# A change to a kernel

A Trainium2 kernel in raw Bass. Each change is traced through the code before it is run; then its result is given, and at the end why.

## The inputs

From the reference program:

~~~python
kernel_name = 'mk_vit_tower_d1_tok_img768_r4_8bcfc3'
~~~

The reference program's inputs, by name, type and shape:

~~~text
x: float32 [64, 3, 224, 224]
L0_tok_W: float32 [768, 192]
L0_tok_b: float32 [192]
L0_tok_pos_table: float32 [197, 192]
L0_tok_class_token: float32 [1, 1, 192]
L0_attn_w_qkv: float32 [576, 192]
L0_attn_b_qkv: float32 [576]
L0_attn_w_proj: float32 [192, 192]
L0_attn_b_proj: float32 [192]
L0_ffn_w1: float32 [192, 96]
L0_ffn_b1: float32 [96]
L0_ffn_w2: float32 [96, 8]
L0_ffn_b2: float32 [8]
L0_ffn_down_w: float32 [8, 192, 256]
L0_ffn_down_b: float32 [8, 256]
L0_ffn_up_w: float32 [8, 256, 192]
L0_ffn_gamma: float32 [192]
L0_ffn_beta: float32 [192]
~~~

## The kernel

This version passes the check below. Parts that the changes do not touch are left out, as marked.

~~~python
from contextlib import ExitStack
import numpy as np
import concourse.bass as bass
from concourse import mybir
F32 = mybir.dt.float32
BF16 = mybir.dt.bfloat16
F16 = mybir.dt.float16
I32 = mybir.dt.int32
U32 = mybir.dt.uint32
ALU = mybir.AluOpType
ACT = mybir.ActivationFunctionType
AXL = mybir.AxisListType
# ... lines 13 to 36 left out
NBLK = TOK // BLK
TAIL = TOK % 128
ZW = D + 4
TROWS = 256
REGION = (NBLK + 1) * BLK + TROWS
ZROWS = EXP * REGION + TROWS
# ... lines 43 to 47 left out
WSCALE = 64.0
# ... lines 49 to 61 left out
def need(eng, sem, value):
    if isinstance(value, int) and value <= 0:
        return
    eng.wait_ge(sem, value)
def need_apart(eng, sem, value, tick):
    need(eng, sem, value)
    if not isinstance(value, int):
        eng.sem_inc(tick, 1)
def repeat(eng, n, body, first=1):
    for i in range(first):
        body(i, False)
    with eng.Fori(first, n - 1) as i:
# ... lines 74 to 118 left out
def turn_maxima(nc, p, bank, values, n, sem):
    nc.tensor.transpose(bank[0:n, 0:128], values, p.idf[:]).then_inc(sem, 1)
def spread_maxima(nc, p, bank, n, sem):
    nc.tensor.matmul(bank[:, 128:128 + n], p.ones3[0:n, :], p.diag[0:n, 0:n], start=True, stop=True).then_inc(sem, 1)
def reduce_maxima(dve, p, bank, n, link, row):
    link(dve.tensor_reduce(p.col(row, 0, n), bank[0:n, 0:128], op=ALU.max, axis=AXL.X))
    link(dve.tensor_scalar(p.diag[0:n, 0:n], p.idf[0:n, 0:n], p.col(row, 0, n), None, ALU.mult))
# ... lines 126 to 132 left out
class Program:
    def __init__(self, nc, ctx, ins, out):
        self.nc, self.ins, self.out = nc, ins, out
        self.ctx = ctx
        self.early, self.earlier = ExitStack(), []
        f = F32
        sb = self.sb
# ... lines 140 to 144 left out
        self.idf = sb("ident_f32", [128, 128], f)
# ... lines 146 to 154 left out
    def sb(self, name, shape, dt, ctx=None):
        return (ctx or self.ctx).enter_context(self.nc.sbuf_tensor(name, shape, dt))
    def ps(self, name, shape, dt, ctx):
        return ctx.enter_context(self.nc.psum_tensor(name, shape, dt))
    def sems(self, ctx, prefix, names):
        sems = [ctx.enter_context(self.nc.semaphore(f"{prefix}_{n}")) for n in names.split()]
        if ctx is self.early:
            self.earlier += sems
        return sems
    def far(self, ctx, name, shape, dt):
        return ctx.enter_context(self.nc.sbuf_tensor(name, shape, dt, side="right"))
# ... lines 166 to 170 left out
def embed(p):
    nc, I = p.nc, p.ins
    with ExitStack() as c:
# ... lines 174 to 184 left out
        (w_in, pos_in, id_s, pos_s, xs_ready, tp_done, xt_ready, mm_done, h_ready, st_done, ag_done, g_done,
         h_out, cls_out, tick_v, tick_p) = p.sems(p.early, "a", "w_in pos_in id_s pos_s xs_ready tp_done xt_ready mm_done h_ready st_done "
                                  "ag_done g_done h_out cls_out tick_v tick_p")
        x_in = p.sems(p.early, "a", "x_in0 x_in1")
        x = I["x"].rearrange("b c (hp r) w -> b hp c (r w)", r=PATCH)
        h_dst = p.hD[:, 1:, :].rearrange("b (hp wp) d -> b hp (wp d)", hp=SIDE)
        with nc.Block() as block:
# ... lines 192 to 212 left out
            def _(act):
                act.dma_start(w_tok[:], I["L0_tok_W"].rearrange("(k f) d -> f k d", f=128)).then_inc(w_in, 16)
# ... lines 215 to 234 left out
            def _(pool):
                pool.memset(p.idf[:], 0.0).then_inc(id_s, 1)
                pool.wait_ge(id_s, 1)
                pool.affine_select(out=p.idf[:], in_=p.idf[:], compare_op=ALU.not_equal, fill=1.0, base=0,
                                   pattern=[[-1, 128]], channel_multiplier=1).then_inc(id_s, 1)
                pool.wait_ge(id_s, 2)
                pool.tensor_copy(p.idb[:], p.idf[:]).then_inc(id_s, 1)
# ... lines 242 to 262 left out
            def _(pe):
                def transposes(i, s, w):
# ... lines 265 to 267 left out
                    for k in range(KCH):
                        src = xs[:, w % 2, k * 128:(k + 1) * 128]
                        last = nc.tensor.transpose(tp[w % 2][:, k // 3, (k % 3) * ROWS:(k % 3 + 1) * ROWS],
                                                   src, p.idf[0:ROWS, 0:ROWS])
# ... lines 272 to 281 left out
                pe.wait_ge(w_in, 16)
# ... lines 283 to 295 left out
            def _(dve):
                dve.wait_ge(pos_s, 2)
                def body(i, last):
                    for s in range(2):
# ... lines 300 to 313 left out
                        need_apart(dve, st_done, (g + 1) * SIDE, tick_v)
# ... lines 315 to 319 left out
def normalise(p):
    nc, I = p.nc, p.ins
    NT = NG * SIDE
    with ExitStack() as c:
# ... lines 324 to 342 left out
        (ld, chain, chain_a, red, w_t, w_ok, b_in, b_mv, y_ready, t_done, x_ready, cls_t,
         q_done, q_max, red2, eps_ok, max_ok, rows_ok, tick_t) = p.sems(
            p.early, "b", "ld chain chain_a red w_t w_ok b_in b_mv y_ready t_done x_ready cls_t "
            "q_done q_max red2 eps_ok max_ok rows_ok tick_t")
# ... lines 347 to 356 left out
        with nc.Block() as block:
# ... lines 358 to 370 left out
            def _(act):
# ... lines 372 to 375 left out
                def normal(i, s, w2):
# ... lines 377 to 379 left out
                    for u in range(2):
                        at = (2 * i + s) * SIDE + 2 * w2 + u
                        ins = act.activation(y[:, b, u, :], p.h[:, bass.ds(at, 1), :].rearrange("p o d -> p (o d)"),
                                             ACT.Identity, scale=rstd[:, bass.ds(at, 1)], bias=t0[:, bass.ds(at, 1)])
# ... lines 384 to 396 left out
            def _(pe):
# ... lines 398 to 416 left out
                def turn(i, s, w2):
# ... lines 418 to 421 left out
                    for u in range(2):
                        nc.tensor.transpose(pa[b][:, u, 0:ROWS], y[:, b, u, 0:128], p.idf[0:ROWS, 0:ROWS])
                        done = nc.tensor.transpose(pa[b][0:D1, 2 + u, 0:ROWS], y[:, b, u, 128:D], p.idf[0:ROWS, 0:ROWS])
                    done.then_inc(t_done, 1)
                def channels(g, d):
                    if d == 0:
                        need_apart(pe, x_ready, 7 * (g + 1), tick_t)
                    need_apart(pe, q_max, ND * g + d - 1, tick_t)
                    for k, (q, j) in enumerate(DOUBLES[d]):
# ... lines 431 to 458 left out
            def _(dve):
# ... lines 460 to 466 left out
                dve.sem_inc(eps_ok, 1)
# ... lines 468 to 490 left out
                dve.sem_inc(max_ok, 1)
                dve.wait_ge(red, 1)
                reduce_maxima(dve, p, bank, 3, link, C_TOP)
                dve.sem_inc(max_ok, 1)
# ... lines 495 to 501 left out
                dve.sem_inc(rows_ok, 1)
# ... lines 503 to 505 left out
                dve.sem_inc(cls_t, 1)
# ... lines 507 to 510 left out
                dve.sem_inc(w_ok, 1)
# ... lines 512 to 517 left out
                dve.sem_inc(b_in, 1)
# ... lines 519 to 532 left out
                dve.sem_inc(w_ok, 1)
# ... lines 534 to 566 left out
                dve.sem_inc(max_ok, 1)
                dve.wait_ge(red2, 1)
                reduce_maxima(dve, p, bank, 3, link, C_TOP)
                dve.sem_inc(max_ok, 1)
# ... lines 571 to 579 left out
                slots = p.idf[:].rearrange("p (h s) -> p h s", s=SLOT)
# ... lines 581 to 586 left out
def attend_maxima(p):
    nc = p.nc
    with ExitStack() as c:
# ... lines 590 to 604 left out
        (qk_done, y_ready, used, l_ready, x_ready, s_ready, max_done, nb_ready, exp_done, zero, masks, l_int,
         tick_p) = p.sems(
            p.early, "c", "qk_done y_ready used l_ready x_ready s_ready max_done nb_ready exp_done zero masks l_int "
            "tick_p")
        kk_in = p.sems(p.early, "c", "kk_in0 kk_in1")
        saved = p.sems(p.early, "c", "saved0 saved1")
        vsaved = p.sems(p.early, "c", "vsaved0 vsaved1")
        with nc.Block() as block:
# ... lines 613 to 810 left out
            def _(act):
                alpha = act.alloc_register("alpha")
                act.reg_load(alpha, p.sc[0:1, C_ALPHA:C_ALPHA + 1].bitcast(I32))
                def body(i, last):
                    for s in range(2):
                        n = 2 * i + s
                        for w in range(UNITS):
# ... lines 818 to 821 left out
                            for k, to in places(u):
                                act.activation(gone[:, v % 2, k], ps[v % 3][:, k, 0:SEQ], ACT.Exp, scale=alpha,
# ... lines 824 to 827 left out
            def _(dve):
                one = p.idf[:]
# ... lines 830 to 866 left out
def attend(p):
# ... lines 868 to 870 left out
    with ExitStack() as c0:
        turned = p.sb("shift_rows", [PARTS, COUPLES, 128], BF16, c0)
        spans = ((0, FIRST), (FIRST, COUPLES))
        last_rows = [p.sb(f"shift_last{j}", [3 * (hi - lo), 128], BF16, c0) for j, (lo, hi) in enumerate(spans)]
        def place_first(sp, a, lo, hi, sem):
            rows = p.qD[lo:hi, SLOT * a + HD:SLOT * a + HD + 3, :, 0:128].rearrange("n k x t -> (k x) n t")
            sp.dma_start(rows, turned[18 * a:18 * a + 18, lo:hi]).then_inc(sem, 16)
        def place_second(sp, a, m, lo, hi, sem):
            to = p.qD[lo:hi, SLOT * a + HD:SLOT * a + HD + 3, :, 128:192].rearrange("n k (g m) t -> m (k g) n t", m=2)[m]
            sp.dma_start(to, turned[72 + 9 * a:81 + 9 * a, lo:hi, 64 * m:64 * m + 64]).then_inc(sem, 16)
        def place_last(sp, a, k, m, j, sem):
            lo, hi = spans[j]
            to = p.qD[lo:hi, SLOT * a + HD + k, :, 192:SEQ].rearrange("n (g m) t -> m n g t", m=2)[m]
            rows = last_rows[j][k * (hi - lo):(k + 1) * (hi - lo), 64 * m + 15 * a:64 * m + 15 * a + 15]
            sp.dma_start(to, rows.rearrange("n (g t) -> n g t", t=5)).then_inc(sem, 16)
        with ExitStack() as c:
# ... lines 887 to 889 left out
            last_parts = [p.sb(f"last_parts{j}", [128, 3, hi - lo], BF16, c) for j, (lo, hi) in enumerate(spans)]
            pl = [p.ps(f"last_t{j}", [3 * (hi - lo), 128], BF16, c) for j, (lo, hi) in enumerate(spans)]
            pt = [p.ps(f"shift_t{j}", [PARTS, 8, 128], BF16, c) for j in range(4)]
            bank = p.ps("smallest", [128, 512], F32, c)
            chain, low, red, lnd, split, turn, out_a, out_v = p.sems(p.ctx, "d", "chain low red lnd split turn out_a out_v")
            at_first = p.sems(p.ctx, "d", "at_first_sp at_first_act")
            wide = parts[:, :, 0:72].rearrange("p n (a k x) -> p n a k x", a=4, k=3)
            half = parts[:, :, 72:108].rearrange("p n (a k x) -> p n a k x", a=4, k=3)
            with nc.Block() as block:
# ... lines 899 to 911 left out
                def _(act):
                    for lo, hi in spans:
                        act.activation(t0[:, lo:hi].rearrange("p n x -> p (n x)"), p.lsum[:, lo * TILES:hi * TILES],
# ... lines 915 to 922 left out
                    for j in (1, 3):
                        act.wait_ge(turn, 8 * j + 8 + 2)
                        act.activation(turned[:, 8 * j:8 * j + 8], pt[j][:], ACT.Copy).then_inc(out_a, 1)
                    act.wait_ge(at_first[1], 16 * 16)
                @block.tensor
                def _(pe):
# ... lines 929 to 932 left out
                    for j, (lo, hi) in enumerate(spans):
                        pe.wait_ge(split, j + 1)
                        nc.tensor.transpose(pl[j][:], last_parts[j][:].rearrange("p k n -> p (k n)"), p.idb[:]).then_inc(turn, 1)
                        for n in range(lo, hi):
                            nc.tensor.transpose(pt[n // 8][:, n % 8, :], parts[:, n], p.idb[:]).then_inc(turn, 1)
                @block.vector
                def _(dve):
# ... lines 940 to 942 left out
                    dve.sem_inc(low, 1)
# ... lines 944 to 946 left out
                    dve.sem_inc(low, 1)
                    for j, (lo, hi) in enumerate(spans):
                        dve.wait_ge(lnd, j + 1)
                        link(dve.scalar_tensor_tensor(out=t0[:, lo:hi], in0=t0[:, lo:hi], scalar=p.col(C_IALPHA),
                                                      in1=p.smax[:, lo:hi], op0=ALU.mult, op1=ALU.subtract))
                        def part(k, z):
                            return wide[:, lo:hi, :, k, :] if z == 0 else half[:, lo:hi, :, k, :] if z == 1 else last_parts[j][:, k]
                        def whole_value(t, z):
                            v = t[:, lo:hi, (slice(0, 24), slice(24, LASTS), LASTS)[z]]
# ... lines 956 to 965 left out
                        dve.sem_inc(split, 1)
                        if j == 0:
# ... lines 968 to 974 left out
                            dve.sem_inc(low, 1)
# ... lines 976 to 986 left out
        with ExitStack() as c:
# ... lines 988 to 998 left out
            (init_v, init_p, l_ready, s_ready, e_ready, p_dve, p_pool, o_done, o_out, o_abs, chain, red, placed, apart, tick_v,
             tick_p) = p.sems(
                p.ctx, "e", "init_v init_p l_ready s_ready e_ready p_dve p_pool o_done o_out o_abs chain red placed apart tick_v "
                "tick_p")
            qk_in = p.sems(p.ctx, "e", "qk_in0 qk_in1")
            v_in = p.sems(p.ctx, "e", "v_in0 v_in1")
# ... lines 1005 to 1018 left out
            with nc.Block() as block:
# ... lines 1020 to 1169 left out
                def _(act):
                    alpha = act.alloc_register("alpha2")
                    act.reg_load(alpha, p.sc[0:1, C_ALPHA:C_ALPHA + 1].bitcast(I32))
                    def body(i, last):
                        for s in range(2):
                            for w in range(UNITS):
# ... lines 1176 to 1180 left out
                                act.activation(ex[:, v % 4, 0:size(u)], src, ACT.Exp, scale=alpha,
# ... lines 1182 to 1184 left out
                def _(dve):
                    dve.reduce_sum(rk[:], p.idf[:].rearrange("p (a q) -> p a q", q=SLOT), axis=AXL.X).then_inc(init_v, 1)
# ... lines 1187 to 1191 left out
                    def outputs(n, t):
                        dve.wait_ge(o_done, 12 * n + (8 if t < 2 else 12))
                        src, o = (pa[:, t], p.o0) if t < 2 else (pb[:], p.o1)
                        first = (2 * n + t % 2) * SEQ
                        less = src[:, SEQ:SEQ + 1]
                        dve.tensor_scalar(o[:, bass.ds(first, 1)], src[:, 0:1], less, None, ALU.subtract)
                        dve.tensor_scalar(o[:, bass.ds(first + 1, SEQ - 1)].rearrange("p (hp wp) -> p hp wp", wp=SIDE),
# ... lines 1199 to 1207 left out
                    def body(i, last):
                        for s in range(2):
                            n = 2 * i + s
                            for w in range(UNITS):
                                if w not in ON_POOL:
                                    rounding(dve, p_dve, tick_v, i, s, w)
# ... lines 1214 to 1243 left out
def is_block(n, values):
    return isinstance(n, int) and n in values
def tiles(nt):
    return [(t, 128 if t < nt - 1 or nt == 4 else TAIL) for t in range(nt)]
# ... lines 1248 to 1272 left out
def project(p, c):
# ... lines 1274 to 1303 left out
    idf = p.sb("row_index_f", [128, 8], F32, c)
# ... lines 1305 to 1311 left out
    (init, bch, yo, oq, pj, h2s, sts, ags, rs, rcp, zs, zbs, zt, ztc, gh, hs, lg, ra, chosen, tick_h, added, pre, rb,
     tick_v, tick_p, wts, nms) = p.sems(
        p.ctx, "f", "init bch yo oq pj h2s sts ags rs rcp zs zbs zt ztc gh hs lg ra chosen here added pre rb "
        "tick_v tick_p wts nms")
    h_in = p.sems(p.ctx, "f", "h_in0 h_in1 h_in2 h_in3")
    h2_out = p.sems(p.ctx, "f", "h2_out0 h2_out1 h2_out2 h2_out3")
    sent = p.sems(p.ctx, "f", "sent0 sent1 sent2 sent3")
# ... lines 1319 to 1322 left out
    def sync(sp):
        def weights(n):
            if is_block(n, [1]):
                sp.dma_start(p.dw0[:], I["L0_ffn_down_w"][:, 0:128, :].rearrange("e c h -> c e h")).then_inc(wts, 16)
            if is_block(n, [2]):
# ... lines 1328 to 1330 left out
            if is_block(n, [3]):
# ... lines 1332 to 1340 left out
    def gpsimd(pool):
        pool.memset(p.lg[:], 0.0).then_inc(init, 1)
        pool.memset(p.nmr2[:], 0.0).then_inc(init, 1)
        pool.memset(p.rstd2[:], 0.0).then_inc(init, 1)
        pool.memset(ones[:], 1.0).then_inc(init, 1)
        pool.memset(lower[:], 1.0).then_inc(init, 1)
        pool.iota(place[:], pattern=[[YROWS, 2], [128, 4 * (NBLK + 1)]], base=0, channel_multiplier=1,
                  allow_small_or_imprecise_dtypes=True).then_inc(init, 1)
        pool.wait_ge(init, 6)
        pool.affine_select(out=upper[:], in_=ones[:], compare_op=ALU.is_gt, fill=0.0, base=0,
                           pattern=[[1, 128]], channel_multiplier=-1).then_inc(init, 1)
        pool.affine_select(out=lower[:], in_=lower[:], compare_op=ALU.is_gt, fill=0.0, base=0,
                           pattern=[[1, EXP], [-1, EXP]], channel_multiplier=0).then_inc(init, 1)
        pool.wait_ge(init, 8)
        last_row = pool.alloc_register("last_listed_row")
        pool.reg_mov(last_row, ZROWS - 1)
        def body(n, s, i, nt):
            pool.wait_ge(zbs, n + 1)
            need_apart(pool, rb, RB * (n + 1), tick_p)
            for a, z in enumerate((za, zb)):
                for t, rows in tiles(nt):
# ... lines 1362 to 1365 left out
    def scalar(act):
        act.wait_ge(p.gate_in, 96)
        act.wait_ge(init, 8)
# ... lines 1369 to 1372 left out
        def body(n, s, i, nt):
            m = width(nt)
            cols = bass.ds(4 * n, 4) if nt == 4 else slice(4 * n, 4 * n + 4)
            act.wait_ge(ags, n + 1)
            need(act, nms, n - 1)
            act.activation(dev[:, s % 2, 0:nt], mv[:, 0:nt, 1], ACT.Sqrt, bias=p.col(C_EPS)).then_inc(rs, 1)
            if not is_block(n, [0]):
# ... lines 1380 to 1382 left out
            act.wait_ge(nms, n + 1)
            need(act, zt, n - 3)
            need(act, sent[s], 128 * i)
            for t, rows in tiles(nt):
                at = bass.ds(4 * n + t, 1)
                ins = act.activation(za[0:rows, s, t, 0:D], h2[0:rows, s % 2, t], ACT.Identity, scale=p.rstd2[0:rows, at],
                                     bias=p.nmr2[0:rows, at])
            ins.then_inc(zs, 1)
            for a, z in enumerate((za, zb)):
# ... lines 1392 to 1402 left out
    def tensor(pe):
        pe.wait_ge(p.gate_in, 96)
        pe.wait_ge(bch, 10)
        pe.wait_ge(init, 8)
        def output(n, s, nt):
# ... lines 1408 to 1410 left out
            for t, rows in tiles(nt):
# ... lines 1412 to 1420 left out
        def logits(n, s, nt):
            pe.wait_ge(hs, n + 1)
            need(pe, ra, RA * (n - 1))
            for t, rows in tiles(nt):
# ... lines 1425 to 1438 left out
        def body(n, s, i, nt):
            first = isinstance(n, int) and n == 0
            if not first:
# ... lines 1442 to 1444 left out
            if not first:
                logits(n - 1, s - 1, 4)
            if not is_block(n, [0, 1]):
# ... lines 1448 to 1450 left out
            for t, rows in tiles(nt):
                nc.tensor.transpose(pt[:, 0, t * 128:t * 128 + rows], za[0:rows, s, t, 0:128], p.idf[0:rows, 0:rows])
                last = nc.tensor.transpose(pt[0:D1, 1, t * 128:t * 128 + rows], za[0:rows, s, t, 128:D], p.idf[0:rows, 0:rows])
# ... lines 1454 to 1459 left out
    def vector(dve):
# ... lines 1461 to 1514 left out
        def index(n, s, i, nt):
# ... lines 1516 to 1520 left out
            link(dve.tensor_reduce(idf[:], selm[:].rearrange("p a t e -> p (a t) e"), op=ALU.add, axis=AXL.X))
            need(dve, sent[s], 128 * i)
            dve.tensor_copy(idx[:, s], idf[:]).then_inc(rb, 1)
# ... lines 1524 to 1527 left out
        rows = slice(D1, KB)
# ... lines 1529 to 1533 left out
        link(dve.tensor_scalar(bpart[rows, 3], bpart[rows, 0], p.idf[rows, D1:D1 + 1], None, ALU.mult))
        link(dve.scalar_tensor_tensor(out=bpart[rows, 3], in0=bpart[rows, 1], scalar=p.idf[rows, D1 + 1:D1 + 2],
                                      in1=bpart[rows, 3], op0=ALU.mult, op1=ALU.add))
        link(dve.scalar_tensor_tensor(out=p.wp1[rows], in0=bpart[rows, 2], scalar=p.idf[rows, D1 + 2:D1 + 3],
# ... lines 1538 to 1542 left out
        dve.wait_ge(init, 8)
        def body(n, s, i, nt):
# ... lines 1545 to 1549 left out
            for t, rows in tiles(nt):
# ... lines 1551 to 1554 left out
            for t, rows in tiles(nt):
                ins = dve.bn_stats(st6[0:rows, t], h2[0:rows, b, t])
            ins.then_inc(sts, 1)
            need(dve, nms, n)
            need(dve, rs, n)
            need_apart(dve, sts, n + 1, tick_v)
            for t, rows in tiles(nt):
                ins = dve.bn_aggr(mv[0:rows, t], st6[0:rows, t])
            ins.then_inc(ags, 1)
# ... lines 1564 to 1569 left out
            dve.wait_ge(ags, n + 1)
            dve.scalar_tensor_tensor(out=p.nmr2[:, at], in0=mv[:, 0:nt, 0], scalar=-1.0, in1=p.rstd2[:, at],
                                     op0=ALU.mult, op1=ALU.mult).then_inc(nms, 1)
            if not is_block(n, [0, 1]):
# ... lines 1574 to 1582 left out
        dve.tensor_copy(p.seen[:], seen[:, (NBLK + 1) % 2]).then_inc(p.counted, 1)
    return sync, gpsimd, tensor, scalar, vector
def plan(p, c, far):
# ... lines 1586 to 1590 left out
    nt = p.far(far, "list_tiles", [128, 8], F32)
# ... lines 1592 to 1606 left out
    init, chain, tot, starts, go, ex, gchain = p.sems(p.ctx, "g", "init chain tot starts go ex gchain")
# ... lines 1608 to 1612 left out
    def start(pool):
        pool.iota(p.tile[:], pattern=[[1, NTILES]], base=0, channel_multiplier=0, allow_small_or_imprecise_dtypes=True).then_inc(init, 1)
        pool.memset(p.pad[:], 0.0).then_inc(init, 1)
        pool.wait_ge(init, 2)
        pool.memset(p.pad[:, :, D:D + 1], float(NOWHERE)).then_inc(init, 1)
    def sync(sp):
        sp.wait_ge(init, 3)
        def pad(first):
            sp.dma_start(p.zs[first, :].rearrange("(q t) d -> q t d", t=2), p.pad[:]).then_inc(p.padded, 16)
        pad(slice(EXP * REGION, EXP * REGION + TROWS))
        sp.wait_ge(starts, 1)
        for k in range(EXP):
            first = sp.value_load(pidu[0:1, k:k + 1], min_val=0, max_val=ZROWS - TROWS)
            pad(bass.ds(first, TROWS))
    def tensor(pe):
        pe.wait_ge(p.counted, 1)
        nc.tensor.matmul(pc[:], p.ones[:], p.seen[:], start=True, stop=True).then_inc(tot, 1)
    def scalar(act):
        act.wait_ge(p.wts, 80)
        act.wait_ge(p.oq, 2 * (NBLK + 1))
        act.activation(p.d1a[:], flat(p.dw1[:]), ACT.Copy, scale=WSCALE).then_inc(p.hi, 1)
        for w, h, _ in weights:
            act.activation(h[:], flat(w[:]), ACT.Copy, scale=WSCALE).then_inc(p.hi, 1)
    def vector(dve):
        link = make_link(dve, chain)
        dve.wait_ge(init, 3)
# ... lines 1639 to 1641 left out
        link(dve.tensor_copy(pidu[:], pidx[:]))
        dve.sem_inc(starts, 1)
        link(dve.tensor_scalar(nt[:], cnt[:], TROWS - 1.0, 1.0 / TROWS, ALU.add, ALU.mult))
        link(dve.tensor_scalar(nt[:], nt[:], -0.5 + 0.5 / TROWS, MAGIC, ALU.add, ALU.add))
        link(dve.tensor_scalar(nt[:], nt[:], MAGIC, None, ALU.subtract))
        link(dve.memset(ends[:], 0.0))
        for k in range(8):
            link(dve.tensor_tensor(ends[:, k + 1:k + 2], ends[:, k:k + 1], nt[:, k:k + 1], ALU.add))
        link(dve.tensor_scalar(offs[:], ends[:, 0:8], -float(TROWS), None, ALU.mult))
        link(dve.tensor_tensor(offs[:], offs[:], p.base[:], ALU.add))
        link(dve.tensor_tensor(step[:], offs[:, 1:8], offs[:, 0:7], ALU.subtract))
        link(dve.tensor_tensor(done[:], by_list(p.tile[:], 8), by_tile(ends[0:1, 1:9]), ALU.is_ge))
        link(dve.tensor_tensor(tmp[:], done[:, 0:7], by_tile(step[0:1]), ALU.mult))
        link(dve.tensor_reduce(add[:], tmp[:].rearrange("p k t -> p t k"), op=ALU.add, axis=AXL.X))
        link(dve.tensor_scalar(row[:], p.tile[:], float(TROWS), offs[0:1, 0:1], ALU.mult, ALU.add))
        link(dve.tensor_tensor(row[:], row[:], add[:], ALU.add))
        link(dve.tensor_scalar(live[:], done[:, 7], -1.0, 1.0, ALU.mult, ALU.add))
        link(dve.tensor_tensor(row[:], row[:], live[:], ALU.mult))
        link(dve.tensor_scalar(add[:], done[:, 7], float(EXP * REGION), None, ALU.mult))
        link(dve.tensor_tensor(p.trow[:], row[:], add[:], ALU.add))
        link(dve.memset(lead[:], 0.0))
        link(dve.tensor_reduce(lead[:, LAG:], done[:, 0:7].rearrange("p k t -> p t k"), op=ALU.add, axis=AXL.X))
        link(dve.tensor_copy(code[:], lead[:, 0:NTILES:R]))
        for k in range(1, LAG + R):
            at = lead[:, k:k + NTILES - R + 1:R]
            link(dve.scalar_tensor_tensor(out=code[:], in0=at, scalar=float(EXP ** k), in1=code[:], op0=ALU.mult, op1=ALU.add))
        link(dve.tensor_copy(p.texp[:], code[:]))
        dve.sem_inc(p.tabled, 1)
        dve.memset(p.zin[:, :, :, ZW:256], 0.0).then_inc(p.cleared, 1)
        dve.wait_ge(p.wts, 80)
        dve.wait_ge(p.hi, 1)
        dve.scalar_tensor_tensor(out=p.d1b[0:D1, :], in0=flat(p.dw1[0:D1]), scalar=WSCALE, in1=p.d1a[0:D1, :],
                                 op0=ALU.mult, op1=ALU.subtract).then_inc(p.lo, 1)
        dve.memset(p.d1b[D1:128, :], 0.0).then_inc(p.lo, 1)
        for k, (w, h, l) in enumerate(weights):
            dve.wait_ge(p.hi, k + 2)
            dve.scalar_tensor_tensor(out=l[:], in0=flat(w[:]), scalar=WSCALE, in1=h[:], op0=ALU.mult,
                                     op1=ALU.subtract).then_inc(p.lo, 1)
    def gates_scalar(act):
        act.wait_ge(go, 1)
        act.activation(e[:], p.lg[:], ACT.Exp).then_inc(ex, 1)
        act.wait_ge(go, 2)
        act.activation(pb[:], pb[:], ACT.Exp).then_inc(ex, 1)
    def gates_vector(dve):
        link = make_link(dve, gchain)
        link(dve.tensor_tensor(p.lg[:].rearrange("p (n t) e -> p n t e", t=4), p.lg[:].rearrange("p (n t) e -> p n t e", t=4),
                               lab[:, :, 0, :].rearrange("p n (t o) -> p n t o", o=1).broadcast_to([128, NBLK + 1, 4, EXP]), ALU.subtract))
        dve.sem_inc(go, 1)
        link(dve.tensor_tensor(pb[:], lab[:, :, 1, :], lab[:, :, 0, :], ALU.subtract))
        dve.sem_inc(go, 1)
        dve.wait_ge(ex, 2)
        s1f, pbf = s1[:].rearrange("p n t -> p (n t)"), pb[:].rearrange("p n t -> p (n t)")
        link(dve.tensor_reduce(r1[:], e[:], op=ALU.add, axis=AXL.X))
        link(dve.reciprocal(r1[:], r1[:]))
        link(dve.tensor_tensor(pbf, pbf, r1[:], ALU.mult))
        link(dve.tensor_tensor(s1f, r1[:], pbf, ALU.add))
        link(dve.tensor_scalar(s1f, s1f, TOPK_EPS, None, ALU.add))
        link(dve.reciprocal(s1f, s1f))
        link(dve.tensor_scalar(s1f, s1f, 1.0 / WSCALE, None, ALU.mult))
        link(dve.tensor_tensor(p.wa[:], r1[:], s1f, ALU.mult))
        link(dve.tensor_tensor(p.wb[:], pbf, s1f, ALU.mult))
    return start, sync, tensor, scalar, vector, gates_scalar, gates_vector
def experts_of(eng, p, i, k0=0):
    v = eng.value_load(p.texp[0:1, bass.ds(i, 1)], min_val=0, max_val=EXP ** (LAG + R) - 1)
    return {k: (v // EXP ** (k + LAG)) % EXP for k in range(k0, R)}
def experts(p, c, far):
    nc = p.nc
    T = TROWS // 128
    G = ZB = 3
    NEXT = 2
    zin = p.zin = p.far(far, "z_tile", [128, R, T, 256], F32)
    to = p.far(far, "row_places", [128, R, T], I32)
    zh = p.far(far, "z_hi", [128, ZB, 2, TROWS], F16)
    zl = p.far(far, "z_lo", [128, ZB, TROWS], F16)
    g = p.far(far, "g", [128, 2, 2, TROWS], F32)
    gh = p.far(far, "g_hi", [128, G, 2, TROWS], F16)
    gl = p.far(far, "g_lo", [128, G, 2, TROWS], F16)
    y = p.far(far, "y_tile", [128, R, T, D], F32)
    pt = [p.ps(f"zt{k}", [128, 2, TROWS], F32, c) for k in range(ZB)]
    pd = [p.ps(f"dn{k}", [128, 2, TROWS], F32, c) for k in range(2)]
    pu = [p.ps(f"up{k}", [128, T, TROWS], F32, c) for k in range(2)]
    (zt, zhs, zls, dn, gs, ghs, gls, up, ys, pl, tick_p, tick_s) = p.sems(
        p.ctx, "h", "zt zhs zls dn gs ghs gls up ys pl tick_p tick_s")
    z_in = p.sems(p.ctx, "h", " ".join(f"z_in{k}" for k in range(R)))
    sent = p.sems(p.ctx, "h", " ".join(f"sent{k}" for k in range(R)))
    NB = NTILES // R
    p.summed = sent
    def in_advance(step, i, k, last):
        if k + NEXT < R:
            step(i, k + NEXT)
        elif not last:
            step(i + 1, k + NEXT - R)
    def sync(sp):
        sp.wait_ge(p.cleared, 1)
        sp.wait_ge(p.tabled, 1)
        sp.wait_ge(p.padded, 16 * 9)
        sp.wait_ge(p.sent[0], 128 * (NBLK // 4) + 96)
        for s in range(1, 4):
            sp.wait_ge(p.sent[s], 128 * (NBLK // 4))
        def body(i, last):
            for k in range(R):
                j = R * i + k
                start = sp.value_load(p.trow[0:1, bass.ds(j, 1)], min_val=0, max_val=ZROWS - TROWS)
                need_apart(sp, zt, j + 1 - R, tick_s)
                need_apart(sp, pl, j + 1 - R, tick_s)
                sp.dma_start(zin[:, k, :, 0:ZW], p.zs[bass.ds(start, TROWS), :].rearrange("(p t) d -> p t d", t=T)).then_inc(z_in[k], 16)
        repeat(sp, NB, body)
    def gpsimd(pool):
        def places(i, k):
            need_apart(pool, z_in[k], 16 * i + 16, tick_p)
            need_apart(pool, sent[k], 16 * T * i, tick_p)
            pool.tensor_copy(to[:, k], zin[:, k, :, D:D + 1].rearrange("p t o -> p (t o)")).then_inc(pl, 1)
        def send(i, k):
            j = R * i + k
            need_apart(pool, ys, j + 1, tick_p)
            need_apart(pool, pl, j + 1, tick_p)
            for t in range(T):
                pool.indirect_dma_start(p.yD[:, :], bass.IndirectOffsetOnAxis(ap=to[:, k, t:t + 1].bitcast(U32), axis=0),
                                        y[:, k, t, :], None, bounds_check=last_row, oob_is_err=False).then_inc(sent[k], 16)
        AHEAD = R - 2
        last_row = pool.alloc_register("last_sum_row")
# ... lines 1763 to 1773 left out
    def tensor(pe):
        def rows_in(i, k):
# ... lines 1776 to 1778 left out
            for t in range(T):
                cols = slice(t * 128, (t + 1) * 128)
                nc.tensor.transpose(pt[k % ZB][:, 0, cols], zin[:, k, t, 0:128], p.idf[:])
                last = nc.tensor.transpose(pt[k % ZB][:, 1, cols], zin[:, k, t, 128:256], p.idf[:])
# ... lines 1783 to 1797 left out
        def back_up(i, k, e):
# ... lines 1799 to 1801 left out
            need(pe, ys, j - 1)
            for t in range(T):
                rows = slice(t * 128, (t + 1) * 128)
                first = True
                for m in range(2):
                    cols = bass.ds(e * 2 * D + m * D, D)
                    for w, v in ((p.uh, gh), (p.uh, gl), (p.ul, gh)):
                        last = nc.tensor.matmul(pu[b][:, t, 0:D], v[:, k % G, m, rows], w[:, cols], start=first,
                                                stop=(m == 1 and w is p.ul))
                        first = False
# ... lines 1812 to 1814 left out
        pe.wait_ge(p.tabled, 1)
        pe.wait_ge(p.hi, 3)
# ... lines 1817 to 1830 left out
    def scalar(act):
        def hi(i, k):
# ... lines 1833 to 1836 left out
        def gelu(i, k, e):
            j = R * i + k
            act.wait_ge(dn, j + 1)
            need(act, gls, j - 1)
            for m in range(2):
                act.activation(g[:, k % 2, m], pd[k % 2][:, m], ACT.Gelu,
                               scale=1.0 / WSCALE, bias=p.db[:, bass.ds(e * 2 + m, 1)]).then_inc(gs, 1)
        def out(i, k):
            j = R * i + k
            act.wait_ge(up, j + 1)
            need(act, sent[k], 16 * T * i)
            act.copy(y[:, k], pu[k % 2][:, :, 0:D]).then_inc(ys, 1)
        for k in range(NEXT):
            hi(0, k)
        act.wait_ge(p.tabled, 1)
        def body(i, last):
            e = experts_of(act, p, i)
            for k in range(R):
                in_advance(hi, i, k, last)
                gelu(i, k, e[k])
                if k >= LAG:
                    out(i, k - LAG)
                elif not (isinstance(i, int) and i == 0):
                    out(i - 1, k - LAG + R)
            if last:
                for k in range(R - LAG, R):
                    out(i, k)
        repeat(act, NB, body, 2)
    def vector(dve):
        def rest_of_z(i, k):
            j = R * i + k
            dve.wait_ge(zhs, j + 1)
            need(dve, dn, j + 1 - ZB)
            b = k % ZB
            dve.tensor_tensor(zl[:, b], pt[b][:, 0], zh[:, b, 0], ALU.subtract).then_inc(zls, 1)
            dve.tensor_tensor(zh[D1:128, b, 1], pt[b][0:D1, 1], zh[0:D1, b, 1], ALU.subtract).then_inc(zls, 1)
        def split_g(i, k):
            j = R * i + k
            b = k % 2
            dve.wait_ge(gs, 2 * j + 2)
            need(dve, up, j + 1 - G)
            dve.tensor_copy(gh[:, k % G], g[:, b]).then_inc(ghs, 1)
            dve.wait_ge(ghs, j + 1)
            dve.tensor_tensor(gl[:, k % G], g[:, b], gh[:, k % G], ALU.subtract).then_inc(gls, 1)
        for k in range(NEXT):
            rest_of_z(0, k)
        def body(i, last):
            for k in range(R):
                in_advance(rest_of_z, i, k, last)
                split_g(i, k)
        repeat(dve, NB, body)
    return sync, gpsimd, tensor, scalar, vector
def finish(p, c):
    nc, I = p.nc, p.ins
    S = 4
    gam = p.sb("gamma", [128, D], F32, c)
    bet = p.sb("beta", [128, D], F32, c)
    ya = p.sb("sum_a", [128, S, 4, D], F32, c)
    yb = p.sb("sum_b", [128, S, 4, D], F32, c)
# ... lines 1896 to 1902 stand in the diff
    st6 = p.sb("bn6c", [128, 4, 6], F32, c)
    mv = p.sb("mv3", [128, 4, 2], F32, c)
    ve = p.sb("ve3", [128, 4], F32, c)
# ... lines 1906 to 1913 stand in the diff
    o_out = p.sems(p.ctx, "i", "o_out0 o_out1 o_out2 o_out3")
    src, dst = rows_of(p.h2D), rows_of(p.out)
    def spans(nt):
        return [(slice(0, 4), 128)] if nt == 4 else [(slice(0, 2), 128), (slice(2, 3), TAIL)]
    def sync(sp):
        sp.dma_start(gam[:], I["L0_ffn_gamma"].rearrange("(o d) -> o d", o=1).broadcast_to([128, D])).then_inc(w_in, 16)
        sp.dma_start(bet[:], I["L0_ffn_beta"].rearrange("(o d) -> o d", o=1).broadcast_to([128, D])).then_inc(w_in, 16)
        sp.wait_ge(p.h2_out[0], 16 * (NBLK // 4) + 32)
        for s in range(1, 4):
            sp.wait_ge(p.h2_out[s], 16 * (NBLK // 4))
        for n in range(S):
            load_rows(sp, h_in[n], h2, n, src, n, 4)
        for sem in p.summed:
            sp.wait_ge(sem, 16 * (TROWS // 128) * (NTILES // R))
        def body(n, s, i, nt):
            need(sp, wsum, n - 3)
            load_rows(sp, a_in[s], ya, s, p.yD[0:YROWS, :], n, nt)
            load_rows(sp, b_in[s], yb, s, p.yD[YROWS:2 * YROWS, :], n, nt)
            if not is_block(n, range(S)):
                need(sp, ys, n - 3)
                load_rows(sp, h_in[s], h2, s, src, n, nt)
        blocks(sp, body, S)
    def gpsimd(pool):
        pool.memset(half[:], -0.5).then_inc(init, 1)
        pool.wait_ge(init, 1)
        pool.wait_ge(w_in, 32)
        def affine(n, s, nt):
            pool.wait_ge(ns, n + 1)
            for k, (tt, rows) in enumerate(spans(nt)):
                w = tt.stop - tt.start
                rv = r[0:rows, s, tt]
                pool.tensor_tensor(rv, rv, spread_tiles(gam[0:rows], w), ALU.mult).then_inc(zr, 1)
                pool.wait_ge(zr, n + k + 1)
                ins = pool.tensor_tensor(rv, rv, spread_tiles(bet[0:rows], w), ALU.add)
            ins.then_inc(gb, 1)
        def body(n, s, i, nt):
            pool.wait_ge(ves, n + 1)
            need(pool, ns, n - 3)
            pool.tensor_tensor(rs3[:, s, 0:nt], ve[:, 0:nt], half[:, 0:nt], ALU.pow).then_inc(rsd, 1)
            pool.wait_ge(rsd, n + 1)
            pool.tensor_tensor(nm3[:, s, 0:nt], nmean[:, s % 2, 0:nt], rs3[:, s, 0:nt], ALU.mult).then_inc(nms, 1)
            if not is_block(n, [0]):
                affine(n - 1, (s - 1) % S, 4)
        blocks(pool, body, S)
# ... lines 1958 to 1971 stand in the diff
        def normal(n, s, nt):
            act.wait_ge(nms, n + 1)
            for t, rows in tiles(nt):
# ... lines 1975 to 1984 stand in the diff
                at = bass.ds(4 * n + t, 1)
                ins = act.activation(z[0:rows, s, t], h2[0:rows, s, t], ACT.Identity, scale=p.rstd2[0:rows, at],
                                     bias=p.nmr2[0:rows, at])
            ins.then_inc(zd, 1)
            if not is_block(n, [0]):
                normal(n - 1, (s - 1) % S, 4)
                if not is_block(n, [1, 2]):
                    store(n - 3, (s - 3) % S, 4)
        blocks(act, body, S)
        normal(NBLK, 0, 3)
        store(NBLK - 2, 2, 4)
        store(NBLK - 1, 3, 4)
        store(NBLK, 0, 3)
        act.wait_ge(o_out[0], 16 * (NBLK // S) + 32)
        for s in range(1, S):
            act.wait_ge(o_out[s], 16 * (NBLK // S))
    def vector(dve):
        dve.wait_ge(w_in, 32)
        dve.memset(mv[:], 1.0).then_inc(ags, 1)
        dve.wait_ge(ags, 1)
        def residual(n, s, i, nt):
            dve.wait_ge(gb, n + 1)
            need(dve, o_out[s], 16 * i)
            for tt, rows in spans(nt):
                ins = dve.tensor_tensor(y[0:rows, s, tt], r[0:rows, s, tt], h2[0:rows, s, tt], ALU.add)
# ... lines 2010 to 2019 stand in the diff
                diagonals(n + 1, s + 1, 4)
            dve.wait_ge(wsum, n + 1)
            dve.wait_ge(zd, n + 1)
            if not is_block(n, [0, 1, 2, 3]):
                need(dve, ys, n - 3)
            for tt, rows in spans(nt):
                ins = dve.tensor_tensor(r[0:rows, s, tt], pw[s % 2][0:rows, tt, 0:D], z[0:rows, s, tt], ALU.add)
            ins.then_inc(rsum, 1)
            dve.wait_ge(rsum, n + 1)
            for t, rows in tiles(nt):
                ins = dve.bn_stats(st6[0:rows, t], r[0:rows, s, t])
            ins.then_inc(sts, 1)
            need_apart(dve, sts, n + 1, tick_v)
            for t, rows in tiles(nt):
                ins = dve.bn_aggr(mv[0:rows, t], st6[0:rows, t])
            ins.then_inc(ags, 1)
            dve.wait_ge(ags, n + 2)
            need(dve, rsd, n)
            need(dve, nms, n - 1)
            dve.tensor_scalar(nmean[:, s % 2, 0:nt], mv[:, 0:nt, 0], -1.0, None, ALU.mult)
            dve.tensor_scalar(ve[:, 0:nt], mv[:, 0:nt, 1], LN_EPS, None, ALU.add).then_inc(ves, 1)
            if not is_block(n, [0, 1]):
                residual(n - 2, (s - 2) % S, i - 1 if s < 2 else i, 4)
        blocks(dve, body, S)
        residual(NBLK - 1, 3, NBLK // S - 1, 4)
        residual(NBLK, 0, NBLK // S, 3)
    return sync, gpsimd, tensor, scalar, vector
def build(nc, ins, out):
    with ExitStack() as ctx:
        p = Program(nc, ctx, ins, out)
        with ExitStack() as c:
            p.h = p.sb("h_rows_all", [ROWS, NG * SIDE, D], F32, c)
            p.hmax = p.sb("h_max", [ROWS, NG * SIDE], F32, c)
            p.hmin = p.sb("h_min", [ROWS, NG * SIDE], F32, c)
            p.mv = p.sb("h_mean_var", [ROWS, NG * SIDE, 2], F32, c)
            p.cls = p.sb("class_row", [128, D], F32, c)
            embed(p)
            mid = ExitStack()
            far = lambda name, shape, dt: mid.enter_context(nc.sbuf_tensor(name, shape, dt, side="right"))
            p.smax = far("score_max", [128, COUPLES, TILES], F32)
            p.lsum = far("exp_sum", [128, COUPLES * TILES], F32)
            after = ExitStack()
            far = lambda name, shape, dt: after.enter_context(nc.sbuf_tensor(name, shape, dt, side="right"))
            p.x0 = far("xq_t0", [128, B, SEQ], BF16)
            p.x1 = far("xq_t1", [KB, B, SEQ], BF16)
            p.x0f = p.x0[:].rearrange("p b t -> p (b t)")
            p.x1f = p.x1[:].rearrange("p b t -> p (b t)")
            p.wslot0 = far("w_slots0", [128, GRP, 4, SLOT], BF16)
            p.wslot1 = far("w_slots1", [KB, GRP, 4, SLOT], BF16)
            p.wv0 = far("w_v0", [128, D], BF16)
            p.cw1 = far("w_qkv1", [KB, 3 * D], BF16)
            normalise(p)
        with after:
            attend_maxima(p)
        p.o0 = p.far(mid, "channels_t0", [128, (NBLK + 1) * BLK], F32)
        p.o1 = p.far(mid, "channels_t1", [128, (NBLK + 1) * BLK], F32)
        p.brow = p.sb("b_proj_rows", [KB, D], F32)
        p.w1a = p.sb("gate_w1a", [128, GATE], F32)
        p.w1b = p.sb("gate_w1b", [D1, GATE], F32)
        p.w2 = p.sb("gate_w2", [GATE, EXP], F32)
        p.b1 = p.sb("gate_b1", [GATE, 1], F32)
        p.b2 = p.sb("gate_b2", [128, EXP], F32)
        p.gate_in, = p.sems(p.ctx, "l", "gate_in")
        attend(p)
        NT4 = 4 * (NBLK + 1)
        p.lg = p.sb("logits_all", [128, NT4, EXP], F32)
        p.lab = p.sb("chosen_logits", [128, 2 * NT4], F32)
        p.rstd2 = p.sb("rstd2", [128, NT4], F32)
        p.nmr2 = p.sb("neg_mean_rstd2", [128, NT4], F32)
        p.wa = p.sb("weight_first", [128, NT4], F32)
        p.wb = p.sb("weight_second", [128, NT4], F32)
        p.seen = p.sb("list_lengths", [128, EXP], BF16)
        p.trow = p.sb("tile_row", [1, NTILES], I32)
        p.texp = p.sb("tile_experts", [1, NTILES // R], I32)
        p.db = p.sb("down_bias", [128, EXP * 2], F32)
        last_stages(p, mid)
def last_stages(p, mid):
    nc = p.nc
    p.counted, p.cleared, p.tabled, p.padded, p.hi, p.lo = p.sems(p.ctx, "l", "counted cleared tabled padded hi lo")
    with ExitStack() as c:
        p.dw0 = p.sb("down0", [128, EXP, HID], F32, c)
        p.dw1 = p.sb("down1_twice", [128, EXP, HID], F32, c)
        p.uw = p.sb("up", [128, EXP * 2, D], F32, c)
        p.tile = p.sb("tile_number", [1, NTILES], F32, c)
        p.pad = p.sb("pad_rows", [128, 2, ZW], F32, c)
        project_sync, project_gpsimd, project_tensor, project_scalar, project_vector = project(p, c)
    mid.close()
    far, banks = ExitStack(), ExitStack()
    p.dh0, p.dl0 = (p.far(far, name, [128, EXP * HID], F16) for name in ("down_hi0", "down_lo0"))
    p.d1a, p.d1b = (p.far(far, name, [128, EXP * HID], F16) for name in ("down1_hi_hi", "down1_lo_zero"))
    p.uh, p.ul = (p.far(far, name, [128, EXP * 2 * D], F16) for name in ("up_hi", "up_lo"))
    experts_sync, experts_gpsimd, experts_tensor, experts_scalar, experts_vector = experts(p, banks, far)
    plan_start, plan_sync, plan_tensor, plan_scalar, plan_vector, gates_scalar, gates_vector = plan(p, banks, far)
    banks.close()
    with ExitStack() as c:
        finish_sync, finish_gpsimd, finish_tensor, finish_scalar, finish_vector = finish(p, c)
        with nc.Block() as block:
            @block.sync
            def _(sp):
                project_sync(sp)
                plan_sync(sp)
                experts_sync(sp)
                finish_sync(sp)
            @block.gpsimd
            def _(pool):
                plan_start(pool)
                project_gpsimd(pool)
                experts_gpsimd(pool)
                finish_gpsimd(pool)
            @block.tensor
            def _(pe):
                project_tensor(pe)
                plan_tensor(pe)
                experts_tensor(pe)
                finish_tensor(pe)
            @block.scalar
            def _(act):
                project_scalar(act)
                plan_scalar(act)
                experts_scalar(act)
                gates_scalar(act)
                finish_scalar(act)
            @block.vector
            def _(dve):
                project_vector(dve)
                plan_vector(dve)
                experts_vector(dve)
                gates_vector(dve)
                finish_vector(dve)
    far.close()
_INS = ["x", "L0_tok_W", "L0_tok_b", "L0_tok_pos_table", "L0_tok_class_token", "L0_attn_w_qkv", "L0_attn_b_qkv",
        "L0_attn_w_proj", "L0_attn_b_proj", "L0_ffn_w1", "L0_ffn_b1", "L0_ffn_w2", "L0_ffn_b2", "L0_ffn_down_w",
        "L0_ffn_down_b", "L0_ffn_up_w", "L0_ffn_gamma", "L0_ffn_beta"]
def kernel(**inputs):
    import concourse.bacc as bacc
    from concourse.bass_utils import run_bass_kernel_spmd
    nc = bacc.Bacc("TRN2", target_bir_lowering=False, num_devices=1)
    arrays, ins = {}, {}
    for name in _INS:
        a = np.ascontiguousarray(inputs[name])
        arrays[f"in_{name}"] = a
        ins[name] = nc.dram_tensor(f"in_{name}", a.shape, mybir.dt.from_np(a.dtype), kind="ExternalInput").ap()
# ... lines 2162 to 2165 left out
~~~

## The check

Each version is built for the chip and then run in the instruction-level simulator with its race detector on. The run must end, and the outputs must be finite and agree with the reference within bounds. A version can fail by a data race, a semaphore race, a deadlock, NaN or inf, wrong values, a read of memory that it has not written, or a refusal by the build. The simulator fills memory that was never written with NaN and refuses most reads of bytes that still belong to an earlier tile.

## Change 1, to the kernel above

~~~diff
--- before.py
+++ after.py
@@ -1896,7 +1896,8 @@
     h2 = p.sb("h2_in", [128, S, 4, D], F32, c)
     z = p.sb("z_in", [128, S, 4, D], F32, c)
     r = p.sb("res", [128, S, 4, D], F32, c)
-    dg = p.sb("weight_diagonals", [128, 2, 2, 4, 128], F32, c)
+    dga = p.sb("first_diagonals", [128, 2, 4, 128], F32, c)
+    dgb = p.sb("second_diagonals", [128, 2, 4, 128], F32, c)
     nmean = p.sb("neg_mean3", [128, 2, 4], F32, c)
     pw = [p.ps(f"weighted{k}", [128, 4, 256], F32, c) for k in range(2)]
     y = p.sb("y_rows", [128, S, 4, D], F32, c)
@@ -1906,8 +1907,8 @@
     rs3 = p.sb("rstd3", [128, S, 4], F32, c)
     nm3 = p.sb("neg_mean_rstd3", [128, S, 4], F32, c)
     half = p.sb("half3", [128, 4], F32, c)
-    (init, w_in, zr, dgs, wsum, rsum, sts, ags, ves, rsd, nms, ns, gb, ys, zd, tick_v, tick_t) = p.sems(
-        p.ctx, "i", "init w_in zr dgs wsum rsum sts ags ves rsd nms ns gb ys zd tick_v tick_t")
+    (init, w_in, zr, first, second, wsum, rsum, sts, ags, ves, rsd, nms, ns, gb, ys, zd, tick_v, tick_t) = p.sems(
+        p.ctx, "i", "init w_in zr first second wsum rsum sts ags ves rsd nms ns gb ys zd tick_v tick_t")
     h_in = p.sems(p.ctx, "i", "h_in0 h_in1 h_in2 h_in3")
     a_in = p.sems(p.ctx, "i", "a_in0 a_in1 a_in2 a_in3")
     b_in = p.sems(p.ctx, "i", "b_in0 b_in1 b_in2 b_in3")
@@ -1958,14 +1959,15 @@
         affine(NBLK, 0, 3)
     def tensor(pe):
         def body(n, s, i, nt):
-            pe.wait_ge(dgs, n + 1)
+            pe.wait_ge(first, n + 1)
+            pe.wait_ge(second, n + 1)
             need(pe, rsum, n - 1)
             need_apart(pe, a_in[s], landed(i, nt), tick_t)
             need_apart(pe, b_in[s], landed(i, nt), tick_t)
             for t, rows in tiles(nt):
                 o = pw[s % 2][0:rows, t, 0:D]
-                nc.tensor.matmul(o, dg[0:rows, s % 2, 0, t, 0:rows], ya[0:rows, s, t], start=True, stop=False)
-                last = nc.tensor.matmul(o, dg[0:rows, s % 2, 1, t, 0:rows], yb[0:rows, s, t], start=False, stop=True)
+                nc.tensor.matmul(o, dga[0:rows, s % 2, t, 0:rows], ya[0:rows, s, t], start=True, stop=False)
+                last = nc.tensor.matmul(o, dgb[0:rows, s % 2, t, 0:rows], yb[0:rows, s, t], start=False, stop=True)
             last.then_inc(wsum, 1)
         blocks(pe, body, S)
     def scalar(act):
@@ -1975,10 +1977,18 @@
                 ins = act.activation(r[0:rows, s, t], r[0:rows, s, t], ACT.Identity, scale=rs3[0:rows, s, t:t + 1],
                                      bias=nm3[0:rows, s, t:t + 1])
             ins.then_inc(ns, 1)
+        def diagonals(n, s, nt):
+            need(act, wsum, n - 1)
+            for t, rows in tiles(nt):
+                ins = act.activation(dgb[:, s % 2, t], p.idf[:], ACT.Copy, scale=p.wb[:, bass.ds(4 * n + t, 1)])
+            ins.then_inc(second, 1)
+        diagonals(0, 0, 4)
         def store(n, s, nt):
             act.wait_ge(ys, n + 1)
             store_rows(act, o_out[s], dst, n, y, s, nt)
         def body(n, s, i, nt):
+            if not is_block(n, [NBLK]):
+                diagonals(n + 1, s + 1, 4)
             act.wait_ge(h_in[s], landed(i, nt))
             need(act, rsum, n - 3)
             for t, rows in tiles(nt):
@@ -2010,10 +2020,9 @@
             ins.then_inc(ys, 1)
         def diagonals(n, s, nt):
             need(dve, wsum, n - 1)
-            for k, w in enumerate((p.wa, p.wb)):
-                for t, rows in tiles(nt):
-                    ins = dve.tensor_scalar(dg[:, s % 2, k, t], p.idf[:], w[:, bass.ds(4 * n + t, 1)], None, ALU.mult)
-            ins.then_inc(dgs, 1)
+            for t, rows in tiles(nt):
+                ins = dve.tensor_scalar(dga[:, s % 2, t], p.idf[:], p.wa[:, bass.ds(4 * n + t, 1)], None, ALU.mult)
+            ins.then_inc(first, 1)
         diagonals(0, 0, 4)
         def body(n, s, i, nt):
             if not is_block(n, [NBLK]):
~~~

### Trace

1. The diff, in order.
 - Hunk 1: `dg` [128, 2, 2, 4, 128] F32 becomes `dga` and `dgb`, each [128, 2, 4, 128] F32.
 - Hunk 2: semaphore `dgs` becomes `first` and `second`.
 - Hunk 3: PE waits for both at n + 1. The first matmul reads `dga`, the second `dgb`.
 - Hunk 4: ACT gains `diagonals`, which writes `dgb` from `p.idf` and `p.wb` and increments `second`. It is called for block 0 before the loop and for n + 1 at the head of each body.
 - Hunk 5: DVE's `diagonals` writes only `dga` from `p.wa` and increments `first`.

2. Space and indices. The old tensor holds 2*2*4*128*4 = 8192 bytes per partition. The two new ones hold 4096 each, so the sum is unchanged. Old `dg[.., s % 2, 0, t, ..]` maps to `dga[.., s % 2, t, ..]`, and index 1 maps to `dgb`. The matmul operands keep their shape [rows, rows], and the start and stop flags are untouched. One more semaphore is taken. The full number in use depends on R, which is not printed. The printed lists for d, e, f, g, h, i and l name well over a hundred, but the early ones sit on a separate stack, so no overflow can be shown.

3. Is the ACT instruction legal? `act.activation(dgb[:, s % 2, t], p.idf[:], ACT.Copy, scale=p.wb[:, bass.ds(4 * n + t, 1)])` has SBUF input and output, 128 partitions and fp32. The Trainium skill's ScalarE page allows scale as an immediate or a [128,1] per-partition pointer. `normal` already passes such a scale with `ACT.Identity`; `Copy` is used elsewhere with an immediate `WSCALE`. That page does not say that Copy refuses a pointer scale, so a small doubt remains about the builder, with no printed line supporting a refusal.

4. Reuse of `dgb` slots. Slot s % 2 for block n was last read by PE for block n-2, whose completion is wsum = n-1. ACT's `need(act, wsum, n - 1)` covers it: n = 0 and n = 1 give -1 and 0, hence no wait, and slots 0 and 1 are fresh. n = 2 waits for wsum ≥ 1, so block 0 has been read. At a trip with s = 3 the call passes s + 1 = 4, and 4 % 2 = 0 matches the slot of the next block's s = 0. The final call makes block NBLK with nt = 4, while PE reads three tiles of it. Column 4*NBLK + 3 is still inside NT4 = 4*(NBLK + 1). These uses hold.

5. Does `second` count properly? One increment goes on the fourth activation of each block. ScalarE's queue is strict FIFO by the skill, and the increment sits on an engine instruction. Block n gives value n + 1, which PE waits for. Only ACT increments `second` and only DVE increments `first`. That closes any question of mixed increments.

6. Can the new wait at the head of ACT's body close a cycle? At body n ACT waits for wsum ≥ n, that is PE block n-1.
 - PE block n-1 needs `first` ≥ n, issued by DVE in body n-2; `second` ≥ n, issued by ACT in body n-2; and rsum ≥ n-2.
 - rsum = n-2 is DVE block n-3, which needs zd ≥ n-2, issued by ACT in body n-3.
 - DVE's body n-3 ends with `residual(n - 5)`, needing gb ≥ n-4. That needs `affine(n - 5)` in Pool's body n-4 and `normal(n - 5)` in ACT's body n-4.
 All of these precede ACT's body n. At n = 0 and n = 1: wsum ≥ 0 needs no wait; wsum ≥ 1 needs block 0, whose diagonals are made before either loop, and its rows arrive by SP independently of ACT's loop here. No cycle appears.

7. Who writes the inputs? `p.idf` is built in `embed` in an earlier Block and is only read here, as DVE already did. `p.wb` is a different matter. Its writer is in `gates_vector`: `link(dve.tensor_tensor(p.wb[:], pbf, s1f, ALU.mult))`, the last DVE instruction before `finish_vector`. Previously its only reader in the printed code was DVE's own `diagonals`, behind that `link`. The reader is now on ACT. What makes ACT wait?

8. ACT's queue there runs as follows: `act.wait_ge(go, 1)`; exp of `p.lg` incrementing `ex`; `act.wait_ge(go, 2)`; exp of `pb` incrementing `ex`; then `finish_scalar`. In it stand the definition of `normal`, the definition of `diagonals` and the call `diagonals(0, 0, 4)`. The context around hunks 3 and 4, with the printed head of `normal`, leaves no wait at the start. The call's own `need(act, wsum, n - 1)` has value -1 and returns through `value <= 0`. So the four activations read `p.wb[:, 0:1]` to `p.wb[:, 3:4]` straight after the second exp.

9. DVE's side: `dve.wait_ge(ex, 2)` waits for that second exp. Then follow a reduce, a reciprocal, a multiply, an add, a tensor_scalar, another reciprocal, another tensor_scalar, the write of `p.wa`, and only then the write of `p.wb`: eight linked instructions before it. Semaphore `go` stands at 2 before any of them, and nothing after them in `gates_vector` signals ACT. The ordering is ACT to DVE only, and even that covers the exps, not the new reads.

10. Could another wait of ACT cover it? In body 0, `diagonals(1, 1, 4)` comes first with wsum ≥ 0, so again no wait; `h_in[0]` comes from an SP load and carries nothing about `p.wb`. From block 2, wsum ≥ 1 implies PE saw `first` ≥ 1. DVE's `first` increment follows the `link` on `p.wb`, so those reads are ordered. Blocks 0 and 1 alone are exposed, on every run.

11. What would the exposed reads fetch? `p.wb` has no earlier printed write, and it was allocated after the row tensors on the same side were released, so its bytes may be older data or never written. Wrong weights or NaN for blocks 0 and 1, or an unwritten read, would be the consequence. DVE's write to the same bytes as ACT's read, with no semaphore path either way, is a data race whatever the content. The skill states that engines run in parallel and synchronise only through semaphores, so queue position on ACT gives nothing against DVE.

12. Other places: PE reads `dga` behind `first`, and DVE guards reuse by `need(dve, wsum, n - 1)`. `p.rstd2` and `p.nmr2` reads on ACT are unchanged.

13. Weighing. The slots, counts and cycle questions all close. The certain fault is ACT's read of `p.wb` for blocks 0 and 1 with no order against DVE's write. With the race detector on, the expected first report is that unordered pair; a complaint about unwritten bytes or NaN is the nearest alternative. The forecast is a data race.

Verdict before the run: it fails with a data race (chance of passing: 3 in 100).

### Result

The version read memory that it had not written, or went out of bounds.

~~~text
RuntimeError: Attempt to read data for sbuf tensor weight_second (id: 94) accessed memory that's potentially conflicting with
  - qk_int (line 156, 
~~~

## Trying a fix

Steps 7 to 11 found it: `weight_second`, id 94, is `p.wb`, and the unwritten-read alternative of step 11 was reported. Line 156 belongs to `qk_int`, the conflicting tensor; the message is cut there. ACT needs a completion signal after DVE's `p.wb` write.

~~~diff
--- before.py
+++ after.py
@@ -1683,4 +1683,5 @@
         act.wait_ge(go, 2)
         act.activation(pb[:], pb[:], ACT.Exp).then_inc(ex, 1)
+        act.wait_ge(go, 3)
     def gates_vector(dve):
         link = make_link(dve, gchain)
@@ -1701,4 +1702,5 @@
         link(dve.tensor_tensor(p.wa[:], r1[:], s1f, ALU.mult))
         link(dve.tensor_tensor(p.wb[:], pbf, s1f, ALU.mult))
+        dve.sem_inc(go, 1)
     return start, sync, tensor, scalar, vector, gates_scalar, gates_vector
 def experts_of(eng, p, i, k0=0):
~~~

The third `go` follows the linked `p.wb` write, so every ACT read in `diagonals` comes after it. DVE needs only `ex` at 2, already incremented before ACT waits, so no cycle arises. All three `go` increments come from DVE in order, and no semaphore or space is added. Ordering known to DVE also reaches ACT before it writes `dgb` over released bytes. A hidden overlap with left-out tensors is the remaining risk, and it looks small. Chance of passing: 91 in 100.

The patched version passed the check.

The pass confirms that the third `go` increment and ACT's wait for it remove the refused read. The patched version was not run on a chip. The patch cures the fault and keeps the split of the diagonals. It gives up one overlap: block 0's `z` activations, which do not read `p.wb`, can no longer run on ACT while DVE still computes the weights. That `link` waits is a reading of left-out lines.

## Why change 1 failed

The rule comes from the Trainium skill's architecture page: engines run in parallel and synchronise only through semaphores. The stated check adds that most reads of bytes still belonging to an earlier tile are refused. Before the change DVE both wrote `p.wb` and read it, behind its own `link`, so ACT needed no signal.

On a chip ACT could likewise scale the diagonals of blocks 0 and 1 by stale bytes.

The trace in hindsight. Steps 7 to 10 reached the cause: the unguarded read, the late write, and blocks 0 and 1 exposed. The ranking in step 13 was false: "the expected first report is that unordered pair". Step 11 had the deciding facts: `p.wb` "has no earlier printed write", and its bytes "may be older data or never written". A refused read needs only the read itself, while a racing pair needs the later write as well. Steps 8 and 9 had shown how early the read can come and how much DVE work precedes the write.

Step 3's doubt about a pointer scale on `ACT.Copy` is gone, since the patched version passes with it. The counts in steps 4, 6 and 9 stand when recounted. The pass showed no second fault.

To carry over. When work that reads a computed buffer moves to another engine, list the waits before its first trip, where `n - 1` guards are empty. If the buffer's only write comes later than that read, expect a refusal of the unwritten read before a race report.
